# A change to a kernel

A Trainium2 kernel in Tile for eight cores. Each change is traced through the code before it is run; then its result is given, and at the end why.

## The inputs

From the reference program:

~~~python
kernel_name = 'mk_adj_resnorm_d1_adj_r2_368dfd'
_drawn_inputs = setup_float32
def setup_float32(seed: int=0):
    np.random.seed(seed)
    _w = jnp.asarray
    def _rec_inputs():
        import jax
        import jax.numpy as jnp
        _gk = jax.random.key(0)
        x = -0.0005963 + 1.001 * jax.random.normal(jax.random.fold_in(_gk, 1), (2048, 256), jnp.float32)
        _a = jax.random.bernoulli(jax.random.fold_in(_gk, 2), 0.0078125, (2048, 2048))
        _a = jnp.logical_or(_a, jnp.swapaxes(_a, -1, -2))
        _a = jnp.logical_or(_a, jnp.eye(2048, dtype=bool))
        _af = _a.astype(jnp.float32)
        adj = _af
        return (x, adj)
    x, adj = _rec_inputs()
    def _L0_gnn_setup():
        import jax, jax.numpy as jnp
        import numpy as np
        N = 3072
        D_IN = 256
        D_OUT = 256
        DENSITY = 0.005
        key = jax.random.key(0)
        ks = jax.random.split(key, 12)
        x = jax.random.normal(ks[0], (N, D_IN), dtype=jnp.float32)
        adj_a = (jax.random.uniform(ks[1], (N, N)) < DENSITY).astype(jnp.float32)
        adj_b = (jax.random.uniform(ks[2], (N, N)) < DENSITY).astype(jnp.float32)
        W_sa = jax.random.normal(ks[3], (D_IN, D_OUT), dtype=jnp.float32) * (1.414 / np.sqrt(D_IN + D_OUT))
        a_sa = jax.random.normal(ks[4], (1, 2 * D_OUT), dtype=jnp.float32) * (1.414 / np.sqrt(1 + 2 * D_OUT))
        stdv = 1.0 / np.sqrt(D_OUT)
        W_gcnb = jax.random.uniform(ks[5], (D_IN, D_OUT), minval=-stdv, maxval=stdv, dtype=jnp.float32)
        b_gcnb = jax.random.uniform(ks[6], (D_OUT,), minval=-stdv, maxval=stdv, dtype=jnp.float32)
        s = 1.0 / np.sqrt(2 * D_IN)
        Wa = jax.random.uniform(ks[7], (1, 2 * D_IN), minval=-s, maxval=s, dtype=jnp.float32)
        ba = jax.random.uniform(ks[8], (1,), minval=-s, maxval=s, dtype=jnp.float32)
        Wb = jax.random.uniform(ks[9], (1, 2 * D_IN), minval=-s, maxval=s, dtype=jnp.float32)
        bb = jax.random.uniform(ks[10], (1,), minval=-s, maxval=s, dtype=jnp.float32)
        return {'x': x, 'adj_a': adj_a, 'adj_b': adj_b, 'W_sa': W_sa, 'a_sa': a_sa, 'W_gcnb': W_gcnb, 'b_gcnb': b_gcnb, 'Wa': Wa, 'ba': ba, 'Wb': Wb, 'bb': bb}
    _L0_gnn_all = _L0_gnn_setup()
    _L0_gnn_in = {k: v for k, v in _L0_gnn_all.items() if k in ('W_sa', 'a_sa', 'W_gcnb', 'b_gcnb', 'Wa', 'ba', 'Wb', 'bb')}
    del _L0_gnn_all
    return {'x': x, 'adj': adj, 'L0_gnn_W_sa': _L0_gnn_in['W_sa'], 'L0_gnn_a_sa': _L0_gnn_in['a_sa'], 'L0_gnn_W_gcnb': _L0_gnn_in['W_gcnb'], 'L0_gnn_b_gcnb': _L0_gnn_in['b_gcnb'], 'L0_gnn_Wa': _L0_gnn_in['Wa'], 'L0_gnn_ba': _L0_gnn_in['ba'], 'L0_gnn_Wb': _L0_gnn_in['Wb'], 'L0_gnn_bb': _L0_gnn_in['bb']}
def setup_float32(seed=0):
    import zlib
    import numpy as np
    out = dict(_drawn_inputs(seed))
    spreads = {}
    factors = {'L0_gnn_a_sa': 5.401, 'L0_gnn_b_gcnb': 8.0, 'L0_gnn_Wa': 4.394}
    for name, (base, spread) in spreads.items():
        noise = np.random.default_rng([zlib.crc32(name.encode()), seed]).standard_normal(out[name].shape)
        drawn = base * np.exp(spread * noise) if base else spread * noise
        out[name] = jnp.asarray(drawn.astype(out[name].dtype))
    for name, factor in factors.items():
        out[name] = (out[name] * factor).astype(out[name].dtype)
    return out
def setup_inputs():
    return {k: jnp.asarray(v).astype(jnp.bfloat16) for k, v in setup_float32(0).items()}
~~~

## The kernel

This version passes the check below.

~~~python
import math
import concourse.bass as bass
import concourse.tile as tile
from concourse import mybir
from concourse.libnrt import ArmIdentity
from concourse.masks import make_identity
from concourse.replica_groups import get_dma_mask_from_physical, logical_to_physical_core_id
BF = mybir.dt.bfloat16
F32 = mybir.dt.float32
ACT = mybir.ActivationFunctionType
ALU = mybir.AluOpType
AX = mybir.AxisListType
P = 128
N = 2048
D = 256
R = 256
NT = N // P
NODE = 128
NWARM = 10
def input_shard_spec():
    return {"adj": (("core_a", "core_b", "hbm"), None)}
def kernel(tc, ins, outs):
    nc = tc.nc
    x, adj = ins["x"], ins["adj"]
    W_sa, a_sa = ins["L0_gnn_W_sa"], ins["L0_gnn_a_sa"]
    W_g, b_g = ins["L0_gnn_W_gcnb"], ins["L0_gnn_b_gcnb"]
    Wa, ba, Wb, bb = (ins["L0_gnn_" + k] for k in ("Wa", "ba", "Wb", "bb"))
    out = outs[0]
    PE, V, S, G = nc.tensor, nc.vector, nc.scalar, nc.gpsimd
    def mm(o, l, r, start=False, stop=False):
        PE.matmul(o, lhsT=l, rhs=r, start=start, stop=stop, skip_group_check=True)
    with (
        tc.sbuf_pool(name="sb", bufs=1) as sb,
        tc.psum_pool(name="ps", bufs=1) as ps,
        tc.manual_schedule(),
    ):
        wsa = sb.tile([P, 2, D], BF, name="wsa")
        acol = sb.tile([P, 4], BF, name="acol")
        arow = sb.tile([1, 2 * D], BF, name="arow")
        xown = sb.tile([P, 2, D], BF, name="xown")
        x_sb = sb.tile([P, NT, D], BF, name="x_sb")
        adj_sb = sb.tile([P, 2, N], BF, name="adj_sb")
        wgx = sb.tile([P, 2, D + 2], BF, name="wgx")
        brow = sb.tile([P, D + 2], BF, name="brow")
        wc = sb.tile([P, 2, 4], BF, name="wc")
        wcol = sb.tile([P, 2, 4], BF, name="wcol")
        slp = sb.tile([P, 2, 2], BF, name="slp")
        ident = sb.tile([P, P], BF, name="ident")
        ones = sb.tile([P, R], BF, name="ones")
        mhalf = sb.tile([P, 2], F32, name="mhalf")
        lneps = sb.tile([P, 1], F32, name="lneps")
        every = [sb.tile([P, 7, D], BF, name=f"every{t}") for t in range(2)]
        mine = [sb.tile([P, D], BF, name=f"mine{t}") for t in range(2)]
        st = sb.tile([P, 2, 9], F32, name="st")
        junk = sb.tile([P, 1], F32, name="junk")
        sro = sb.tile([P, 2], F32, name="sro")
        srg = sb.tile([P, 8, 2], F32, name="srg")
        dhg = [sb.tile([P, 8, D + 2], BF, name=f"dhg{t}") for t in range(2)]
        def load_x(eng, lo, hi):
            eng.dma_start(out=x_sb[:, lo:hi, :], in_=x[P * lo : P * hi, :].rearrange("(t p) d -> p t d", p=P))
        def load_adj(eng, q):
            eng.dma_start(
                out=adj_sb[:, :, 512 * q : 512 * q + 512],
                in_=adj[:, 512 * q : 512 * q + 512].rearrange("(t p) j -> p t j", t=2),
            )
        nc.sync.dma_start(out=wsa[:], in_=W_sa.rearrange("(c p) d -> p c d", p=P))
        load_adj(nc.sync, 0)
        nc.sync.dma_start(out=arow[:], in_=a_sa[:, :])
        pid = S.partition_id()
        S.dma_start(out=xown[:], in_=x[bass.ds(pid * R, R), :].rearrange("(t p) d -> p t d", t=2))
        load_x(nc.sync, 0, 4)
        load_adj(nc.sync, 1)
        load_adj(nc.sync, 2)
        load_x(nc.sync, 4, 8)
        load_x(nc.sync, 8, 12)
        V.memset(ones[:], 1.0)
        V.memset(brow[:], 0.0)
        make_identity(nc, ident[:])
        G.memset(mhalf[:], -0.5)
        G.memset(lneps[:], math.log(1e-5))
        S.activation(junk[:], lneps[:], ACT.Exp)
        for t in range(2):
            V.memset(every[t][:], 0.0)
        V.memset(st[:, :, 6:8], 0.0)
        V.memset(st[:, :, 8:9], 4e-5 * D)
        pm = ps.tile([P, 512], F32, name="pm")
        psl = ps.tile([P, 512], F32, name="psl")
        pT = ps.tile([P, 2, R], F32, name="pT")
        pz = [ps.tile([P, 512], F32, name=f"pz{t}") for t in range(2)]
        def tr_tile(dt, name):
            return ps.tile([P, 1024 if dt == BF else 512], dt, name=name, tag="tr", bufs=3)
        adjT = sb.tile([P, NT, R], BF, name="adjT")
        e1 = sb.tile([P, NT, R], BF, name="e1")
        dm = sb.tile([P, NT, R], BF, name="dm")
        e2 = sb.tile([P, NT, R], BF, name="e2")
        down = sb.tile([P, 2], F32, name="down")
        dho = [sb.tile([P, D + 2], BF, name=f"dho{t}") for t in range(2)]
        xTo = sb.tile([P, 2, R], BF, name="xTo")
        eps = sb.tile([P, 2], F32, name="eps")
        wsaT = sb.tile([P, 2, D], BF, name="wsaT")
        Tb = sb.tile([P, 2, R], BF, name="Tb")
        gate = sb.tile([P, 2, 2], F32, name="gate")
        v1 = sb.tile([P, 2, D], F32, name="v1")
        rs = sb.tile([P, 2], F32, name="rs")
        iga = sb.tile([P, 2], F32, name="iga")
        x2 = sb.tile([P, 2, D], BF, name="x2")
        mv = sb.tile([P, 2, 2], F32, name="mv")
        rstd = sb.tile([P, 2], F32, name="rstd")
        z = [sb.tile([P, D], F32, name=f"z{t}") for t in range(2)]
        th = [sb.tile([P, D], BF, name=f"th{t}") for t in range(2)]
        y = [sb.tile([P, D], BF, name=f"y{t}") for t in range(2)]
        pas = {}
        def warm(n):
            for _ in range(n):
                mm(pz[1][:, 0:R], ones[:, 0:P], ones[:], start=True, stop=True)
        def nsr(j):
            return srg[:, j // 2, j % 2 : j % 2 + 1]
        def adj_transposes(q, lo=0, hi=4, into=None):
            dst = tr_tile(BF, f"pa{q}")[:] if into is None else into
            for u in range(lo, hi):
                pas[4 * q + u] = dst
                j = 4 * q + u
                for t in range(2):
                    PE.transpose(
                        dst[:, u * R + t * P : u * R + t * P + P], adj_sb[:, t, j * P : j * P + P], ident[:]
                    )
        def adj_evac(q, copy, lo=0, hi=4):
            copy(adjT[:, 4 * q + lo : 4 * q + hi, :].rearrange("p t i -> p (t i)"), pas[4 * q + lo][:, R * lo : R * hi])
        def t_mms(q, lo=0, hi=4):
            for j in range(4 * q + lo, 4 * q + hi):
                for c in range(2):
                    mm(pT[:, c, :], x_sb[:, j, c * P : c * P + P], adjT[:, j, :],
                       start=j == 0 and c == 0, stop=j == NT - 1)
        def p_mms(t, par, qs=range(4)):
            for j in (4 * q + 2 * u + par for q in qs for u in range(2)):
                mm(pz[0][:, 0 : D + 1], e2[:, j, 0:P], dhg[par][:, j // 2, 0 : D + 1], start=j == 0, stop=j == NT - 1)
        def p_last(par, lo):
            n = D // 2 + (lo > 0)
            for j in (4 * q + 2 * u + par for q in range(4) for u in range(2)):
                mm(pl[lo > 0][:, 0:n], e2[:, j, P:R], dhg[par][:, j // 2, lo : lo + n],
                   start=j == 0, stop=j == NT - 1)
        def exps(par, qs):
            for j in (4 * q + 2 * u + par for q in qs for u in range(2)):
                S.activation(e1[:, j, :], psl[:, 0:R], ACT.Exp, bias=nsr(j))
        def masks(q):
            js = slice(4 * q, 4 * q + 4)
            V.tensor_scalar(dm[:, js, :], adjT[:, js, :], 0.0, None, op0=ALU.not_equal)
        def mins(par, q):
            w = (slice(None), slice(4 * q + par, 4 * q + 4, 2), slice(None))
            V.tensor_tensor(e2[w], e1[w], dm[w], op=ALU.min)
        def own_rows(t):
            if t == 0:
                S.activation(dho[t][:, 0:D], pz[t][:, 0:D], ACT.Copy, scale=down[:, t : t + 1])
            else:
                V.tensor_scalar(dho[t][:, 0:D], pz[t][:, 0:D], down[:, t : t + 1], None, op0=ALU.mult)
            G.tensor_copy(dho[t][:, D : D + 2], down[:, t : t + 1].to_broadcast([P, 2]))
        def spread(t):
            return cc.remote_dma_broadcast_einops(
                dhg[t][:], dho[t][:], remote_sem=cc.sems[1 + t], repeat="R p f -> S p R f"
            )
        with tc.collective(replica_groups=[list(range(8))], shared_outs=[srg[:], dhg[0][:], dhg[1][:]], sems=3) as cc:
            for o, src in enumerate((ba, bb)):
                G.dma_start(out=brow[0:1, D + o : D + o + 1], in_=src.rearrange("(o d) -> o d", o=1))
            warm(NWARM)
            ptw = tr_tile(BF, "ptw")
            for dc in range(2):
                for kc in range(2):
                    PE.transpose(
                        ptw[:, dc * D + kc * P : dc * D + kc * P + P], wsa[:, kc, dc * P : dc * P + P], ident[:]
                    )
            V.tensor_copy(wsaT[:].rearrange("p a b -> p (a b)"), ptw[:, 0:512])
            adj_transposes(0, 0, 2)
            pac = pm[:, 8:12]
            for c in range(4):
                mm(pac[:, c : c + 1], arow[:, P * c : P * c + P], ones[0:1, 0:1], start=c == 0, stop=True)
            V.tensor_copy(acol[:], pac)
            adj_evac(0, S.copy, 0, 2)
            pxo = [tr_tile(BF, "pxo"), pz[0][:].bitcast(BF)]
            for kc in range(2):
                for t in range(2):
                    PE.transpose(pxo[kc][:, t * P : t * P + P], xown[:, t, kc * P : kc * P + P], ident[:])
            pw = pm[:, 16:20].rearrange("p (k s) -> p k s", k=2)
            for kc in range(2):
                for dc in range(2):
                    mm(pw[:, kc, :], wsaT[:, dc, kc * P : kc * P + P],
                       acol[:].rearrange("p (s c) -> p c s", s=2)[:, dc, :],
                       start=kc == 0 and dc == 0, stop=dc == 1)
            V.tensor_copy(xTo[:, 0, :], pxo[0][:, 0:R])
            V.tensor_scalar(wcol[:, :, 0:2], pw, -0.99, None, op0=ALU.mult)
            V.tensor_copy(xTo[:, 1, :], pxo[1][:, 0:R])
            V.scalar_tensor_tensor(
                wcol[:, :, 2:4], in0=pw, scalar=-0.99, in1=wcol[:, :, 0:2], op0=ALU.mult, op1=ALU.subtract
            )
            V.tensor_scalar(x2[:], xown[:], 2.0, None, op0=ALU.mult)
            adj_transposes(0, 2, 4, into=tr_tile(BF, "pa0b")[:])
            adj_evac(0, S.copy, 2, 4)
            t_mms(0, 0, 1)
            psc = pm[:, 32:36].rearrange("p (t s) -> p t s", t=2)
            for t in range(2):
                for k, (kc, v) in enumerate(((0, 0), (1, 0), (0, 2), (1, 2))):
                    mm(psc[:, t, :], xTo[:, kc, t * P : t * P + P], wcol[:, kc, v : v + 2],
                       start=t == 0 and k == 0, stop=k == 3)
            V.tensor_copy(sro[:], psc[:, :, 1])
            V.memset(adj_sb[:, 0, 1536:1537], 0.0)
            t_mms(0, 1, 2)
            inc = cc.remote_dma_broadcast_einops(srg[:], sro[:], remote_sem=cc.sems[0], repeat="R p f -> S p R f")
            load_adj(nc.sync, 3)
            load_x(nc.sync, 12, 16)
            with nc.allow_non_contiguous_dma(reason="small columns"):
                for g, w in enumerate((Wa, Wb)):
                    nc.sync.dma_start(out=wc[:, g, :], in_=w.rearrange("o (c p) -> p (o c)", p=P))
            nc.sync.dma_start(out=wgx[:, :, 0:D], in_=W_g.rearrange("(c p) d -> p c d", p=P))
            nc.sync.dma_start(out=brow[0:1, 0:D], in_=b_g.rearrange("(o d) -> o d", o=1))
            V.tensor_copy(slp[:, :, 0], psc[:, :, 0])
            V.tensor_tensor(slp[:, :, 1], psc[:, :, 0], slp[:, :, 0], op=ALU.subtract)
            S.activation(down[:], psc[:, :, 1], ACT.Exp, scale=0.01 / 0.99)
            for t in range(2):
                for kc in range(2):
                    mm(pz[t][:, 0:D], xTo[:, kc, t * P : t * P + P], wsa[:, kc, :], start=kc == 0, stop=kc == 1)
            own_rows(0)
            own_rows(1)
            inc0 = spread(0)
            adj_transposes(1)
            adj_evac(1, V.tensor_copy)
            for t in range(2):
                for v in range(2):
                    mm(psl[:, t * P : t * P + P], slp[:, t, v : v + 1].to_broadcast([P, P]), ident[:],
                       start=t == 0 and v == 0, stop=v == 1)
            S.activation(eps[:], psc[:, :, 0], ACT.Exp, bias=lneps[:], scale=-0.01 / 0.99)
            cc.wait_inc(cc.sems[0], inc, acquire=[srg[:]])
            exps(0, range(4))
            adj_transposes(2)
            adj_evac(2, V.tensor_copy)
            G.tensor_copy(junk[:], e1[:, 8, 0:1])
            incs = [inc0, spread(1)]
            G.tensor_copy(wgx[:, :, D : D + 2], wc[:, :, 0:2].rearrange("p g c -> p c g"))
            for t in range(2):
                cc.wait_inc(cc.sems[1 + t], incs[t], acquire=[dhg[t][:]])
        with tc.collective(replica_groups=[list(range(8))], shared_outs=[every[0][:], every[1][:]], sems=4) as cc:
            t_mms(0, 2, 4)
            t_mms(1)
            adj_transposes(3)
            t_mms(2)
            masks(0)
            masks(1)
            mins(0, 0)
            mins(0, 1)
            adj_evac(3, V.tensor_copy)
            t_mms(3)
            masks(2)
            mins(0, 2)
            masks(3)
            mins(0, 3)
            exps(1, range(4))
            V.tensor_copy(Tb[:].rearrange("p a b -> p (a b)"), pT[:].rearrange("p a b -> p (a b)"))
            for q in range(4):
                mins(1, q)
            pl = [tr_tile(F32, "pl"), pz[1]]
            sums = [pz[0][:, D : D + 1], pz[1][:, D // 2 : D // 2 + 1]]
            pv = [tr_tile(F32, f"pv{t}") for t in range(2)]
            def value_bias(t):
                mm(pv[t][:, 0 : D + 2], ones[:, 0:P], brow[:], start=True)
                for c in range(2):
                    mm(pv[t][:, D : D + 2], xTo[:, c, t * P : t * P + P], wc[:, :, 2 + c])
            def value_mms(t):
                for c in range(2):
                    mm(pv[t][:, 0 : D + 2], Tb[:, c, t * P : t * P + P], wgx[:, c, :], stop=c == 1)
            def gates(t):
                S.activation(gate[:, t, :], pv[t][:, D : D + 2], ACT.Tanh, scale=0.5)
                G.tensor_scalar(gate[:, t, :], gate[:, t, :], 1.0, 1e-20, op0=ALU.add, op1=ALU.max)
            def value_scale(t):
                S.activation(v1[:, t, :], pv[t][:, 0:D], ACT.Copy, scale=gate[:, t, 1:2])
            p_mms(0, 0)
            value_bias(0)
            value_bias(1)
            value_mms(0)
            value_mms(1)
            p_mms(0, 1)
            for lo in (D // 2, 0):
                for par in range(2):
                    p_last(par, lo)
            def row_scale(t):
                V.scalar_tensor_tensor(
                    rs[:, t : t + 1], in0=sums[t], scalar=eps[:, t : t + 1], in1=iga[:, t : t + 1],
                    op0=ALU.add, op1=ALU.mult,
                )
            def row_inv(t):
                V.reciprocal(rs[:, t : t + 1], rs[:, t : t + 1])
            def gated(t, lo, hi, src):
                V.scalar_tensor_tensor(
                    z[t][:, lo:hi], in0=src, scalar=rs[:, t : t + 1], in1=v1[:, t, lo:hi], op0=ALU.mult, op1=ALU.add
                )
            def squash(t):
                S.activation(th[t][:], z[t][:], ACT.Tanh, scale=0.25)
            def norm_y(t):
                V.tensor_tensor(y[t][:], th[t][:], x2[:, t, :], op=ALU.add)
            def norm_aggr(t):
                V.bn_aggr(mv[:, t, :], st[:, t, :])
                if t == 0:
                    G.tensor_tensor(rstd[:, 0:1], mv[:, 0, 1:2], mhalf[:, 0:1], op=ALU.pow)
                else:
                    S.activation(rstd[:, 1:2], mv[:, 1, 1:2], ACT.Abs_reciprocal_sqrt)
            def norm_out(t):
                (V if t else G).tensor_scalar(
                    mine[t][:], y[t][:], mv[:, t, 0:1], rstd[:, t : t + 1], op0=ALU.subtract, op1=ALU.mult
                )
            def send(t):
                for arm in tc.SwitchCoreId([mybir.EngineType.Pool], n=NODE):
                    rank = arm.logical % 8
                    base = arm.logical - rank
                    if rank == 0:
                        if t == 0:
                            cc.wait_entry_barrier(synchronizes=[every[0][:], every[1][:]])
                        incs = 0
                        for r in range(1, 8):
                            m = get_dma_mask_from_physical(logical_to_physical_core_id(base + r), arm.pa.phys)
                            incs += m.bit_count()
                        cc.wait_inc(cc.sems[t], incs, acquire=[every[t][:]])
                    else:
                        dst = ArmIdentity(logical_to_physical_core_id(base), n=NODE)
                        m = get_dma_mask_from_physical(arm.pa.phys, dst.pa.phys)
                        cc.remote_dma(
                            every[t][:, rank - 1, :], mine[t][:], remote_sem=cc.sems[t], local_sem=cc.sems[2 + t],
                            pid=dst.pa.pnc, routing_id=dst.pa.rid, dma_engine_mask=m,
                        )
            def sends_done():
                for arm in tc.SwitchCoreId([mybir.EngineType.Pool], n=NODE):
                    rank = arm.logical % 8
                    if rank:
                        dst = logical_to_physical_core_id(arm.logical - rank)
                        m = get_dma_mask_from_physical(arm.pa.phys, dst)
                        for t in range(2):
                            cc.wait_inc(cc.sems[2 + t], m.bit_count(), acquire_for_writing=[mine[t][:]])
            for t in range(2):
                gates(t)
            value_scale(0)
            value_scale(1)
            V.reciprocal(iga[:], gate[:, :, 0])
            row_scale(0)
            row_inv(0)
            gated(0, 0, D, pz[0][:, 0:D])
            squash(0)
            row_scale(1)
            row_inv(1)
            norm_y(0)
            gated(1, D // 2, D, pl[1][:, 0 : D // 2])
            V.bn_stats(st[:, 0, 0:6], y[0][:])
            norm_aggr(0)
            gated(1, 0, D // 2, pl[0][:, 0 : D // 2])
            squash(1)
            norm_out(0)
            send(0)
            norm_y(1)
            V.bn_stats(st[:, 1, 0:6], y[1][:])
            norm_aggr(1)
            norm_out(1)
            send(1)
            sent = G.memset(junk[:], 0.0)
            sends_done()
        oview = out.rearrange("(r t p) d -> t p r d", t=2, p=P)
        for t in range(2):
            nc.sync.dma_start(out=oview[t, :, 0, :], in_=mine[t][:])
        stores = [nc.sync.dma_start(out=oview[t, :, 1:8, :], in_=every[t][:]) for t in range(2)]
        tc.add_manual_dep(stores[0].ins, sent.ins.name,
            mybir.DependencyInfo(mybir.DependencyClass.Sync, mybir.DependencyReason.DATA), reason="sends first")
~~~

## The check

Each version is built for the chip and then run in the instruction-level simulator with its race detector on. The run must end, and the outputs must be finite and agree with the reference within bounds. A version can fail by a data race, a semaphore race, a deadlock, NaN or inf, wrong values, a read of memory that it has not written, or a refusal by the build. The simulator fills memory that was never written with NaN and refuses most reads of bytes that still belong to an earlier tile. Tile gives a tile its slot at its first write; tiles of one tag take their slots in the order in which the code first writes them, while other ready work may be reordered; a deadlock over slots is found when the kernel is built.

## Change 1, to the kernel above

~~~diff
--- before.py
+++ after.py
@@ -97,12 +97,14 @@
         dho = [sb.tile([P, D + 2], BF, name=f"dho{t}") for t in range(2)]
         xTo = sb.tile([P, 2, R], BF, name="xTo")
         eps = sb.tile([P, 2], F32, name="eps")
+        epsb = sb.tile([P, 2, 2], BF, name="epsb")
         wsaT = sb.tile([P, 2, D], BF, name="wsaT")
         Tb = sb.tile([P, 2, R], BF, name="Tb")
         gate = sb.tile([P, 2, 2], F32, name="gate")
         v1 = sb.tile([P, 2, D], F32, name="v1")
         rs = sb.tile([P, 2], F32, name="rs")
-        iga = sb.tile([P, 2], F32, name="iga")
+        ratio = sb.tile([P, 2], F32, name="ratio")
+        quarter = sb.tile([P, 2], F32, name="quarter")
         x2 = sb.tile([P, 2, D], BF, name="x2")
         mv = sb.tile([P, 2, 2], F32, name="mv")
         rstd = sb.tile([P, 2], F32, name="rstd")
@@ -231,6 +233,8 @@
             exps(0, range(4))
             adj_transposes(2)
             adj_evac(2, V.tensor_copy)
+            V.tensor_copy(epsb[:, :, 0], eps[:])
+            V.tensor_tensor(epsb[:, :, 1], eps[:], epsb[:, :, 0], op=ALU.subtract)
             G.tensor_copy(junk[:], e1[:, 8, 0:1])
             incs = [inc0, spread(1)]
             G.tensor_copy(wgx[:, :, D : D + 2], wc[:, :, 0:2].rearrange("p g c -> p c g"))
@@ -268,30 +272,33 @@
             def gates(t):
                 S.activation(gate[:, t, :], pv[t][:, D : D + 2], ACT.Tanh, scale=0.5)
                 G.tensor_scalar(gate[:, t, :], gate[:, t, :], 1.0, 1e-20, op0=ALU.add, op1=ALU.max)
+                G.tensor_tensor(ratio[:, t : t + 1], gate[:, t, 1:2], gate[:, t, 0:1], op=ALU.divide)
+                G.tensor_scalar(quarter[:, t : t + 1], gate[:, t, 0:1], 0.25, None, op0=ALU.mult)
+            def guard(t):
+                for v in range(2):
+                    mm(sums[t], ident[:], epsb[:, t, v : v + 1])
             def value_scale(t):
-                S.activation(v1[:, t, :], pv[t][:, 0:D], ACT.Copy, scale=gate[:, t, 1:2])
+                S.activation(v1[:, t, :], pv[t][:, 0:D], ACT.Copy, scale=ratio[:, t : t + 1])
             p_mms(0, 0)
             value_bias(0)
             value_bias(1)
             value_mms(0)
             value_mms(1)
+            guard(0)
             p_mms(0, 1)
             for lo in (D // 2, 0):
-                for par in range(2):
-                    p_last(par, lo)
-            def row_scale(t):
-                V.scalar_tensor_tensor(
-                    rs[:, t : t + 1], in0=sums[t], scalar=eps[:, t : t + 1], in1=iga[:, t : t + 1],
-                    op0=ALU.add, op1=ALU.mult,
-                )
+                p_last(0, lo)
+                if lo:
+                    guard(1)
+                p_last(1, lo)
             def row_inv(t):
-                V.reciprocal(rs[:, t : t + 1], rs[:, t : t + 1])
+                V.reciprocal(rs[:, t : t + 1], sums[t])
             def gated(t, lo, hi, src):
                 V.scalar_tensor_tensor(
                     z[t][:, lo:hi], in0=src, scalar=rs[:, t : t + 1], in1=v1[:, t, lo:hi], op0=ALU.mult, op1=ALU.add
                 )
             def squash(t):
-                S.activation(th[t][:], z[t][:], ACT.Tanh, scale=0.25)
+                S.activation(th[t][:], z[t][:], ACT.Tanh, scale=quarter[:, t : t + 1])
             def norm_y(t):
                 V.tensor_tensor(y[t][:], th[t][:], x2[:, t, :], op=ALU.add)
             def norm_aggr(t):
@@ -301,7 +308,7 @@
                 else:
                     S.activation(rstd[:, 1:2], mv[:, 1, 1:2], ACT.Abs_reciprocal_sqrt)
             def norm_out(t):
-                (V if t else G).tensor_scalar(
+                V.tensor_scalar(
                     mine[t][:], y[t][:], mv[:, t, 0:1], rstd[:, t : t + 1], op0=ALU.subtract, op1=ALU.mult
                 )
             def send(t):
@@ -335,12 +342,9 @@
                 gates(t)
             value_scale(0)
             value_scale(1)
-            V.reciprocal(iga[:], gate[:, :, 0])
-            row_scale(0)
             row_inv(0)
             gated(0, 0, D, pz[0][:, 0:D])
             squash(0)
-            row_scale(1)
             row_inv(1)
             norm_y(0)
             gated(1, D // 2, D, pl[1][:, 0 : D // 2])
~~~

### Trace

1. The hunks, in order.
 - Tiles: `epsb` [P,2,2] BF is added; `iga` is replaced by `ratio` and `quarter`, both [P,2] F32. Growth is a few dozen bytes per partition.
 - First collective: two V instructions after `adj_evac(2, ...)` fill `epsb` from `eps`.
 - `gates(t)`: two added G instructions write `ratio` and `quarter`. New `guard(t)`: two PE matmuls into `sums[t]`. `value_scale` takes `ratio` as its scale.
 - PE order: `guard(0)` goes between the two `p_mms`, `guard(1)` between the two `p_last` with lo=128. `row_scale` goes; `row_inv` reads `sums[t]` in PSUM; `squash` takes a pointer scale.
 - `norm_out` is on V for both t.
 - The tail loses `V.reciprocal(iga...)` and both `row_scale` calls.

2. Algebra. Let a and b be the two gate values, S the row sum and M the aggregated row. Before, `rs` = 1/((S+eps)/a), z = M·a/(S+eps) + v·b, th = tanh(0.25·z). After, `rs` = 1/(S+eps), z = M/(S+eps) + v·b/a, th = tanh(0.25·a·z). These agree. Index check: previously `iga` came from `gate[:, :, 0]` and v1 used `gate[:, t, 1:2]`; now `ratio` is index 1 divided by index 0, and `quarter` uses index 0. No swap.

3. Can the division overflow? `gates` floors both values with `op1=ALU.max` at 1e-20, and tanh+1 is at most 2. So `ratio` lies between 5e-21 and 2e20, and `quarter` is at least 2.5e-21. With v of order ten, z reaches about 1e21 in F32, far below 3e38, and the product with `quarter` returns to order 0.25·b·v. Where a sits at the floor, M/(S+eps) may be lost in rounding, but its true weight is then 1e-20. No inf, no visible loss.

4. Does `guard(0)` accumulate, or overwrite and lose something? `sums[0]` is `pz[0][:, D : D + 1]`, column 256. `p_mms(0, 0)` runs j = 0, 2, 4, ..., 14; j=0 has start=True over `pz[0][:, 0 : D + 1]`, columns 0 to 256, clearing the bank's bits and setting those of column 256. `guard(0)` has start False: v=0 adds ident.T @ epsb[:,0,0], v=1 adds epsb[:,0,1]. Then `p_mms(0, 1)` runs j = 1, 3, ..., 15, no start, stop at 15. PSUM notes in the Trainium skill state that a matmul without `first_mm` adds where the bit is set and that matmuls complete in order. Column 256 therefore ends as S + hi + lo.

5. `guard(1)`: `sums[1]` is `pz[1][:, D // 2 : D // 2 + 1]`, column 128. At lo=128, `p_last(0, 128)` has n = 64·2+1 = 129 and targets `pl[1]`, which is `pz[1]`, columns 0 to 128, starting at j=0. Then the guard, then `p_last(1, 128)` without a start. At lo=0 the target is `pl[0]`, a separate `tr` tile in another bank with n=128; its start at j=0 cannot clear bits in `pz[1]`. The `if lo:` makes the guard run exactly once. Could another start hit `pz[1]` in between? `warm` and the own-row matmuls are all earlier. Nothing clears it.

6. Matmul operands: ident is BF [128,128], `epsb[:, t, v : v + 1]` is BF [128,1], output is F32 [128,1]. The contraction is over 128 partitions and gives eps for row p on partition p. Is eps laid out per own row? `eps` is the exponential of `psc[:, :, 0]`, [P,2], indexed by t. Yes, the same indexing as the old `scalar=eps[:, t : t + 1]`.

7. Precision: hi is a bf16 of eps and `epsb[:, :, 1]` = eps − hi, also bf16, leaving relative error near 2^-17 on a guard around 1e-5. Both halves are written on V in the order hi, then lo, and lo reads hi; Tile tracks that read after write with its semaphores. The operand mix of F32 and strided bf16 is elementwise arithmetic, with no reduction in low precision.

8. Who writes before the first reads? `epsb` columns 0 and 1 are written for both t in the first collective, and PE first reads `epsb` in `guard(0)` in the second. `eps` is written on S before `exps(0, ...)`. `ratio` and `quarter` columns t are written in `gates(t)`, called for t=0 and 1 before `value_scale(0)` and `squash(0)`. `iga` has no remaining reader: its two uses both lay in removed lines.

9. New blocking? V now waits for S's `eps` after `adj_evac(2, ...)`. S issues `eps` before the waiting `exps`; its input `psc` was finished by PE long before. V's preceding evacuation needs only PE transposes. No edge returns from `eps` to V's new copies. On PE, `guard` needs only `epsb` and `ident`. S's `value_scale(0)` waits for G's `ratio`, which waits for S's earlier tanh pair. That is acyclic.

10. Moving `norm_out(0)` to V: V order is `bn_stats`, `bn_aggr` for t=0, then `gated(1, 0, 128)`, then `norm_out(0)`, which needs `rstd[:, 0:1]` from G's pow. G's pow needs only `bn_aggr`, and G issues it before `send(0)`. G then reads `mine[0]` inside the switch, now a cross-engine edge. Is that form ordered? `mine[1]` is produced by V and sent through the same `send` code, and Tile orders tile accesses generally. In rank 0, Pool sits in `wait_inc` on `sems[0]`, but V no longer depends on it; V's t=1 work needs S's `squash(1)` and not Pool. No cycle, and semaphore counts are untouched.

11. Removed waits: V's `reciprocal(iga)` waited on G. Now `gated` waits on S for `v1`, and S waits on G. `row_inv(0)` reads `pz[0]` after its last PE write, a tracked dependency; PE is by then at most on `pz[1]` or `pl[0]`, other banks. `row_inv(1)` reads `pz[1]` while any remaining PE writes go to `pl[0]`. No same-bank pair is left unordered.

12. Operand legality: G's divide takes F32 SBUF inputs, not PSUM. The Trainium skill does not list which ALU operations Pool accepts; the kernel already uses `ALU.pow` on G. ScalarE accepts a [P,1] pointer scale, per the Trainium skill's ScalarE page. V `reciprocal` has one PSUM input, which is allowed. `norm_out` on V has two F32 pointer scalars, sharing a dtype.

13. Weighing: no race, missing writer or cycle was found. The riskiest new access is the accumulation into `sums[t]` mid-group, closed by the start at j=0 of `p_mms(0, 0)` and `p_last(0, lo)` covering that column. A residual doubt is Pool's divide. The forecast is a pass.

Verdict before the run: it passes the check (chance of passing: 85 in 100).

### Result

The version was refused by the build.

~~~text
AssertionError: tensor_tensor on nc.gpsimd: divide with in0 dt.float32, in1 dt.float32 and out dt.float32 has no Pool-engine datapath: with a floating-point out the Pool engine runs only pow, or add, subtract and mult on floating-point inputs (neuron-cc: NCC_IBIR766 "the Pool engine only supports pow/add/subtract/mult for float TensorTensor", or NCC_IXCG966 / NCC_IXCG083 when in0 is a 32- or 64-bit integer); use nc.vector.tensor_tensor
~~~

## Trying a fix

Steps 12 and 13 left Pool's divide as a doubt, and it is the fault: the refused line is `G.tensor_tensor(ratio...)` with `op=ALU.divide`, whose float32 in0, in1 and out match the message. The presence of `ALU.pow` did not help, because Pool runs only pow, add, subtract and mult for such operands. The repair has to form the same quotient on V, the engine that the message names.

~~~diff
--- before.py
+++ after.py
@@ -273,5 +273,5 @@
                 S.activation(gate[:, t, :], pv[t][:, D : D + 2], ACT.Tanh, scale=0.5)
                 G.tensor_scalar(gate[:, t, :], gate[:, t, :], 1.0, 1e-20, op0=ALU.add, op1=ALU.max)
-                G.tensor_tensor(ratio[:, t : t + 1], gate[:, t, 1:2], gate[:, t, 0:1], op=ALU.divide)
+                V.tensor_tensor(ratio[:, t : t + 1], gate[:, t, 1:2], gate[:, t, 0:1], op=ALU.divide)
                 G.tensor_scalar(quarter[:, t : t + 1], gate[:, t, 0:1], 0.25, None, op0=ALU.mult)
             def guard(t):
~~~

V takes the divide with both inputs in SBUF on the same partitions. It waits for G's floored `gate`, as the removed `V.reciprocal(iga[:], gate[:, :, 0])` did, and S's `value_scale` then waits for V; G waits for neither, so no cycle arises. Tile sizes and semaphore counts stay. The remaining `G.tensor_scalar` for `quarter` uses mult. The risk is a later fault that the build refusal hid, such as one in the guard matmuls, which steps 4 and 5 found sound. Chance of passing: 88 in 100.

The patched version stopped with an error in the simulator.

~~~text
concourse.bass_interp.WorkerFailure: Worker process crashed during simulation: 2 (exit code 1), 3 (exit code 1), 4 (exit code 1), 6 (exit code 1), 7 (exit code 1), 8 (exit code 1)
Worker 2 raised NotImplementedError: DVE TensorTensor wait:S[Pool_88]>=9 out=[dt.float32@ratio_171_set:[[2, 128], [1, 1]]] in=[dt.float32@gate_168_set+1:[[4, 128], [1, 1]], dt.float32@gate_168_set:[[4, 128], [1, 1]]] op=AluOpType.divide  update:S[DVE_88]++1 layer=timed_kernel: divide has no VectorE implementation on trn2 (neuron-cc rejects it); use GpSimd
(The other workers' errors are in this exception's `raised`, and on stderr.)
~~~

### A second try, on top of the first

The first try named the right line but its patch fell short: the build's refusal is gone, and the same quotient now stops on V. Worker 2's message names `divide` with out `ratio` and inputs `gate+1` and `gate`, and says VectorE has no implementation of it on trn2. Its advice to use GpSimd leads back to the first refusal, which allows Pool's `tensor_tensor` only pow, add, subtract and mult on floats. Change 1 brought in the only printed `ALU.divide`, so no other place needs mending. A repair has to form gate 1 over gate 0 without that operation. `V.reciprocal` was already run on `gate[:, :, 0]` in the passing kernel, and mult is accepted. A reciprocal into `ratio`, then a product with `gate[:, t, 1:2]`, keeps the factoring, the PSUM guard and the pointer scale of `squash`.

~~~diff
--- before.py
+++ after.py
@@ -273,5 +273,6 @@
                 S.activation(gate[:, t, :], pv[t][:, D : D + 2], ACT.Tanh, scale=0.5)
                 G.tensor_scalar(gate[:, t, :], gate[:, t, :], 1.0, 1e-20, op0=ALU.add, op1=ALU.max)
-                V.tensor_tensor(ratio[:, t : t + 1], gate[:, t, 1:2], gate[:, t, 0:1], op=ALU.divide)
+                V.reciprocal(ratio[:, t : t + 1], gate[:, t, 0:1])
+                V.tensor_tensor(ratio[:, t : t + 1], gate[:, t, 1:2], ratio[:, t : t + 1], op=ALU.mult)
                 G.tensor_scalar(quarter[:, t : t + 1], gate[:, t, 0:1], 0.25, None, op0=ALU.mult)
             def guard(t):
~~~

Both operations now have a V form that the kernel or its engine already uses. The floor of 1e-20 bounds the reciprocal by 1e20 and the product by 2e20, so float32 does not overflow. V writes `ratio` twice in order and Tile makes S wait for the second write. No semaphore count or tile size changes. The crash came before the outputs were compared, so a later fault may still be hidden, though the guard sums and the algebra recount correctly. Chance of passing: 88 in 100.

The patched version passed the check.

The run confirms that the second patch cures the fault for the check: no divide is left, and the outputs stay within bounds. It was not run on a chip and does not prove the `guard` matmuls or the `norm_out` move separately. The patch gives up the quotient on Pool, so V again takes a reciprocal that waits for G's `gate`, plus a multiply. The code shows no other place to mend.

## Why change 1 failed

Two rules decide the case, each stated by its message. For a floating-point output, Pool's `tensor_tensor` has no divide, and on trn2 VectorE has no implementation of it either, so moving the instruction between these engines cannot help. Before the change nothing asked for one: `V.reciprocal` inverted `gate[:, :, 0]` and the scaled row sum, and each inverse went on as a factor under `ALU.mult`.

On a chip. The build refuses this version, so no program exists and nothing reaches a chip.

The trace in hindsight. Step 12 reached the right instruction and closed it badly, with "the kernel already uses `ALU.pow` on G." It assumed that one accepted operation carries over to divide. The printed code gave a warning but not the full list: its only `tensor_tensor` on G uses `ALU.pow`, while its inverses come from `V.reciprocal`. Step 13 repeated the doubt, yet ranked the PSUM accumulation as riskier. The first try then took the first message's advice to use V as proof that V divides, which the simulator denied.

Step 10 also slipped twice. It has Pool sit in `wait_inc` on rank 0, but that call, as written here, only declares the coming count and holds no engine: that core's later accesses to `every[t]` wait for it. Also, V's t=1 work does wait on Pool through the t=1 `gates` results, though these are issued before `send(0)`, so the finding of no cycle stands. The patched version keeps both the `guard` matmuls and `norm_out` on V, and its pass agrees with the findings of steps 4, 5 and 10 that these are sound.

To carry over. When a change adds a float `tensor_tensor` on Pool, check its op against the set in the first message (pow, or add, subtract and mult on float inputs); another op already accepted there, such as pow, says nothing about divide. Before moving a refused op to another engine, check that this engine has it: on trn2 VectorE has no divide, and `V.reciprocal` with a multiply forms the quotient.
